# Attention output turned by VectorE 32×32 block transposes, an on-chip DMA regroup and a GpSimd residual add, in place of TensorE transposes through PSUM

A Trainium2 kernel in raw Bass, reviewed for correctness before it was run.

## The reference

~~~python
import numpy as np
import jax
import jax.numpy as jnp
def _softmax(x, axis=-1):
    return jax.nn.softmax(x, axis=axis)
def _gelu(x):
    return jax.nn.gelu(x, approximate=True)
def _silu(x):
    return jax.nn.silu(x)
def _sigmoid(x):
    return jax.nn.sigmoid(x)
def _layernorm(x, axis=-1, eps=1e-5):
    m = jnp.mean(x, axis=axis, keepdims=True)
    v = jnp.var(x, axis=axis, keepdims=True)
    return (x - m) / jnp.sqrt(v + eps)
def _scatter_add(tgt, idx, src, axis=0):
    return tgt.at[idx].add(src)
def _segment_sum(src, seg, n):
    return jax.ops.segment_sum(src, seg, n)
kernel_name = 'mk_conv_preact_d1_conv_nchw256_61aab5'
def setup_inputs(seed: int = 0):
    np.random.seed(seed)
    _w = jnp.asarray
    def _rec_inputs():
        import jax
        import jax.numpy as jnp
        _gk = jax.random.key(seed)
        x = -0.0002928 + 1 * jax.random.normal(jax.random.fold_in(_gk, 1), (4, 256, 64, 64), jnp.float32)
        return x
    x = _rec_inputs()
    def _L0_conv_setup():
        import jax, jax.numpy as jnp
        import numpy as np
        B, C, H, W = (4, 256, 64, 64)
        CQ = C // 4
        key = jax.random.key(seed)
        k1, k2, k3, k4, k5 = jax.random.split(key, 5)
        x = jax.random.normal(k1, (B, C, H, W), dtype=jnp.float32)
        Wq = jax.random.normal(k2, (CQ, C), dtype=jnp.float32) * (1.0 / np.sqrt(C))
        Wk = jax.random.normal(k3, (CQ, C), dtype=jnp.float32) * (1.0 / np.sqrt(C))
        Wv = jax.random.normal(k4, (C, C), dtype=jnp.float32) * (1.0 / np.sqrt(C))
        gamma = jax.random.normal(k5, (1,), dtype=jnp.float32)
        return {'x': x, 'Wq': Wq, 'Wk': Wk, 'Wv': Wv, 'gamma': gamma}
    _L0_conv_all = _L0_conv_setup()
    _L0_conv_in = {k: v for k, v in _L0_conv_all.items() if k in ('Wq', 'Wk', 'Wv', 'gamma', )}
    del _L0_conv_all
    return {
        "x": x,
        "L0_conv_Wq": _L0_conv_in["Wq"],
        "L0_conv_Wk": _L0_conv_in["Wk"],
        "L0_conv_Wv": _L0_conv_in["Wv"],
        "L0_conv_gamma": _L0_conv_in["gamma"],
    }
def reference(x, L0_conv_Wq, L0_conv_Wk, L0_conv_Wv, L0_conv_gamma):
    import jax
    import jax.numpy as jnp
    def _L0_conv_ref(x, Wq, Wk, Wv, gamma):
        import jax, jax.numpy as jnp
        import numpy as np
        B, C, H, W = (4, 256, 64, 64)
        CQ = C // 4
        size = x.shape
        xf = x.reshape(size[0], size[1], -1)
        f = jnp.einsum('qc,bcn->bqn', Wq, xf)
        g = jnp.einsum('qc,bcn->bqn', Wk, xf)
        h = jnp.einsum('vc,bcn->bvn', Wv, xf)
        scores = jnp.einsum('bqn,bqm->bnm', f, g)
        beta = jax.nn.softmax(scores, axis=1)
        o = jnp.einsum('bvn,bnm->bvm', h, beta)
        out = gamma[0] * o + xf
        return out.reshape(size)
    def _gn(v, G=32, eps=1e-5):
        B_, C_, H_, W_ = v.shape
        g = v.reshape(B_, G, C_ // G, H_, W_)
        m = jnp.mean(g, axis=(2, 3, 4), keepdims=True)
        s = jnp.var(g, axis=(2, 3, 4), keepdims=True)
        return ((g - m) / jnp.sqrt(s + eps)).reshape(v.shape)
    def _ln_c(v, eps=1e-6):
        m = jnp.mean(v, axis=1, keepdims=True)
        s = jnp.var(v, axis=1, keepdims=True)
        return (v - m) / jnp.sqrt(s + eps)
    def _ln_t(v, eps=1e-5):
        m = jnp.mean(v, axis=-1, keepdims=True)
        s = jnp.var(v, axis=-1, keepdims=True)
        return (v - m) / jnp.sqrt(s + eps)
    def _to_tokens(v):
        B_, C_, H_, W_ = v.shape
        return v.reshape(B_, C_, H_ * W_).transpose(0, 2, 1)
    def _from_tokens(t, like):
        B_, C_, H_, W_ = like.shape
        return t.transpose(0, 2, 1).reshape(B_, C_, H_, W_)
    x = x + _L0_conv_ref(_gn(x), L0_conv_Wq, L0_conv_Wk, L0_conv_Wv, L0_conv_gamma)
    return x
_drawn_inputs = setup_inputs
def setup_inputs(seed=0):
    import zlib
    import numpy as np
    out = dict(_drawn_inputs(seed))
    spreads = {}
    factors = {}
    for name, (base, spread) in spreads.items():
        noise = np.random.default_rng([zlib.crc32(name.encode()), seed]).standard_normal(out[name].shape)
        drawn = base * np.exp(spread * noise) if base else spread * noise
        out[name] = jnp.asarray(drawn.astype(out[name].dtype))
    for name, factor in factors.items():
        out[name] = (out[name] * factor).astype(out[name].dtype)
    return out
~~~

## The kernel before

This version passed the check below.

~~~python
import concourse.bass as bass
from concourse import mybir
from contextlib import ExitStack
def groupnorm_attention(nc, x, wqT, wkT, wvT, gamma, out):
    f32, f16, i32 = mybir.dt.float32, mybir.dt.float16, mybir.dt.int32
    ALU, ACT, AX = mybir.AluOpType, mybir.ActivationFunctionType, mybir.AxisListType
    BATCH, C, N = x.shape
    P = 128
    H = C // P
    CQ = wqT.shape[1]
    M = 256
    CPB = N // M
    K = BATCH * CPB
    T = N // P
    GT = 4
    G = T // GT
    GW = GT * M
    MB2 = M // P
    RING = 4
    FGW = 512
    NFG = N // FGW
    NPC = 4
    PC = N // NPC
    VW = C + 2 + C
    VL0 = C + 2
    GN = 8
    NG = 32 // GN
    EPS = 1e-5
    SHIFT = 8.0
    RSQRT_GUESS = 0x5F3759DF
    COEF = 22
    COEF_VAR = 10
    SUB_LEAD = 4
    EXP_LEAD = 3
    FG_FIRST = CPB - 3
    V_FIRST = CPB - 1
    STAT_FIRST = 1
    VARS_AT = 5
    ROOTS_AT = 6
    NORM_FIRST = 7
    assert 2 * CQ == P and C == H * P and G == NFG == 8 and MB2 == 2 and CPB == 16
    FG_AT = {(FG_FIRST, 3 + i): i for i in range(5)} | {(FG_FIRST + 1, 3 + i): 5 + i for i in range(3)}
    V_AT = {(V_FIRST, 3 + i): i for i in range(4)}
    V_LATE = {(0, 3 + i): 4 + i for i in range(4)}
    xv = x.rearrange("b (h p) n -> b p h n", p=P)
    ov = out.rearrange("b (h p) n -> b p h n", p=P)
    with ExitStack() as ctx:
        def sb(name, shape, dt):
            return ctx.enter_context(nc.sbuf_tensor(name, shape, dt))
        def sem(name):
            return ctx.enter_context(nc.semaphore(name))
        F1 = sb("F1", [P, N], f16)
        G1 = sb("G1", [P, N], f16)
        GL = sb("GL", [P, N], f16)
        V = sb("V", [P, T * VW], f16)
        XH = sb("XH", [P, H, N], f16)
        XL = sb("XL", [P, H, N], f16)
        wqk = sb("wqk", [P, H, P], f32)
        wv = sb("wv", [P, H, C], f32)
        wqkh = sb("wqkh", [P, H, P], f16)
        wqkl = sb("wqkl", [P, H, P], f16)
        wvh = sb("wvh", [P, H, C], f16)
        wvl = sb("wvl", [P, H, C], f16)
        gam = sb("gam", [P, 1], f32)
        ident = sb("ident", [P, P], f32)
        SC = sb("SC", [P, 2 * T * M], f32)
        x0 = SC[:, T * M:2 * T * M].rearrange("p (h n) -> p h n", h=H)
        PH = sb("PH", [P, RING, GW], f16)
        PL = sb("PL", [P, RING, GW], f16)
        OSB = sb("OSB", [P, MB2, C], f32)
        RES = sb("RES", [P, 2, H, M], f32)
        xin = sb("xin", [P, H, PC], f32)
        xres = sb("xres", [P, H, M], f32)
        MX = sb("MX", [P, 2 * M], f32)
        mxc = sb("mxc", [P, MB2], f32)
        rden = sb("rden", [P, MB2], f32)
        stats = sb("stats", [P, H, NPC * 2, 6], f32)
        mv = sb("mv", [P, H, 2], f32)
        cm = sb("cm", [P, 32], f32)
        cv = sb("cv", [P, 32], f32)
        tm = sb("tm", [P, NG, GN], f32)
        tv = sb("tv", [P, NG, GN], f32)
        gmean = sb("gmean", [P, NG], f32)
        gvar = sb("gvar", [P, NG], f32)
        gr = sb("gr", [P, NG], f32)
        gt = sb("gt", [P, NG], f32)
        bm = sb("bm", [P, NG, GN], f32)
        br = sb("br", [P, NG, GN], f32)
        nmean = sb("nmean", [P, 32], f32)
        nrstd = sb("nrstd", [P, 32], f32)
        rscale = sb("rscale", [P, 2, H], f32)
        rbias = sb("rbias", [P, 2, H], f32)
        O = ctx.enter_context(nc.psum_tensor("O", [P, 2, MB2, 512], f32))
        S = ctx.enter_context(nc.psum_tensor("S", [P, GW], f32))
        XM = ctx.enter_context(nc.psum_tensor("XM", [P, 512], f32))
        MB = ctx.enter_context(nc.psum_tensor("MB", [P, 512], f32))
        w_in = sem("w_in")
        x0_in = [sem(f"x0_in{i}") for i in range(NPC)]
        xin_in = sem("xin_in")
        xres_in = sem("xres_in")
        out_stored = [sem("out_stored0"), sem("out_stored1")]
        consts = sem("consts")
        w_split = sem("w_split")
        w_hi = sem("w_hi")
        xin_read = sem("xin_read")
        x0_measured = sem("x0_measured")
        coef_step = sem("coef_step")
        coefs_ready = sem("coefs_ready")
        res_coefs = sem("res_coefs")
        xn_ready = sem("xn_ready")
        xh_ready = sem("xh_ready")
        xl_ready = [sem("xl_ready0"), sem("xl_ready1")]
        fg_ready = sem("fg_ready")
        fg_hi = sem("fg_hi")
        fg_done = sem("fg_done")
        v_ready = sem("v_ready")
        v_hi = sem("v_hi")
        v_done = sem("v_done")
        s_ready = sem("s_ready")
        s_stored = sem("s_stored")
        s_maxed = sem("s_maxed")
        mx_turned = sem("mx_turned")
        mxc_ready = sem("mxc_ready")
        mb_ready = sem("mb_ready")
        sub_ready = sem("sub_ready")
        exp_done = sem("exp_done")
        pl_ready = sem("pl_ready")
        weighed = sem("weighed")
        rden_ready = sem("rden_ready")
        osb_ready = sem("osb_ready")
        ot_ready = sem("ot_ready")
        res_ready = sem("res_ready")
        out_ready = sem("out_ready")
        block = ctx.enter_context(nc.Block())
        def sc(s):
            k, g = divmod(s, G)
            first = (k % 2) * T * M + g * GW
            return SC[:, first:first + GW]
        def piece(p):
            return slice(p * PC, (p + 1) * PC)
        def late_values(k, g):
            b, j = divmod(k, CPB)
            if (j, g) in V_AT and b + 1 < BATCH:
                return (b + 1) * G + V_AT[j, g]
            if (j, g) in V_LATE and b > 0:
                return b * G + V_LATE[j, g]
            return None
        def next_fg(k, g):
            b, j = divmod(k, CPB)
            if (j, g) in FG_AT and b + 1 < BATCH:
                return (b + 1) * NFG + FG_AT[j, g]
            return None
        @block.sync
        def _(sp):
            for q in range(NPC):
                sp.dma_start(x0[:, :, piece(q)], xv[0, :, :, piece(q)]).then_inc(x0_in[q], 16)
            sp.dma_start(wqk[:, :, 0:CQ], wqT.rearrange("(h p) q -> p h q", p=P)).then_inc(w_in, 16)
            sp.dma_start(wqk[:, :, CQ:P], wkT.rearrange("(h p) q -> p h q", p=P)).then_inc(w_in, 16)
            sp.dma_start(wv[:, :, :], wvT.rearrange("(h p) v -> p h v", p=P)).then_inc(w_in, 16)
            sp.dma_start(gam[:, :], gamma).then_inc(w_in, 16)
            def residual_input(k):
                b, j = divmod(k, CPB)
                sp.dma_start(xres[:, :, :], xv[b, :, :, j * M:(j + 1) * M]).then_inc(xres_in, 16)
            def store(k):
                b, j = divmod(k, CPB)
                sp.wait_ge(out_ready, k + 1)
                sp.dma_start(ov[b, :, :, j * M:(j + 1) * M], RES[:, k % 2, :, :]).then_inc(out_stored[k % 2], 16)
            def load(b, p):
                sp.dma_start(xin[:, :, :], xv[b, :, :, piece(p)]).then_inc(xin_in, 16)
            residual_input(0)
            for k in range(K):
                b, j = divmod(k, CPB)
                if k > 0:
                    store(k - 1)
                if k + 1 < K:
                    sp.wait_ge(res_ready, k + 1)
                    residual_input(k + 1)
                if b + 1 < BATCH:
                    p = j - STAT_FIRST + 1
                    if 0 <= p < NPC:
                        if p > 0:
                            sp.wait_ge(xin_read, b * NPC + p)
                        elif b > 0:
                            sp.wait_ge(xl_ready[1], NPC * (b + 1))
                            sp.wait_ge(xl_ready[0], NPC * (b + 1))
                        load(b + 1, p)
                    p = j - NORM_FIRST + 1
                    if j == STAT_FIRST + NPC - 1:
                        sp.wait_ge(xin_read, (b + 1) * NPC)
                        load(b + 1, 0)
                    elif 0 < p < NPC:
                        sp.wait_ge(xl_ready[1], NPC * (b + 1) + p)
                        load(b + 1, p)
            store(K - 1)
            for parity in range(2):
                sp.wait_ge(out_stored[parity], 16 * K // 2)
        @block.gpsimd
        def _(pool):
            pool.memset(V[:, :].rearrange("p (t w) -> p t w", w=VW)[:, :, C:C + 1], 1.0).then_inc(consts, 1)
            pool.memset(ident[:, :], 0.0).then_inc(consts, 1)
            pool.wait_ge(consts, 2)
            pool.affine_select(out=ident[:, :], in_=ident[:, :], compare_op=ALU.not_equal, fill=1.0,
                               base=0, pattern=[[-1, P]], channel_multiplier=1).then_inc(consts, 1)
            for q in range(NPC):
                pool.wait_ge(xh_ready, 2 * q + 2)
                pool.tensor_tensor(XL[:, 1, piece(q)], x0[:, 1, piece(q)], XH[:, 1, piece(q)],
                                   ALU.subtract).then_inc(xl_ready[1], 1)
            def low_weights(s):
                pool.wait_ge(exp_done, s + 1)
                pool.tensor_tensor(PL[:, s % RING, :], sc(s), PH[:, s % RING, :], ALU.subtract).then_inc(pl_ready, 1)
            def residual(k):
                b = k // CPB
                pool.wait_ge(res_coefs, b + 1)
                pool.wait_ge(xres_in, 16 * (k + 1))
                if k >= 2:
                    pool.wait_ge(out_stored[k % 2], 16 * (k // 2))
                for h in range(H):
                    r = pool.tensor_scalar(RES[:, k % 2, h, :], xres[:, h, :], rscale[:, b % 2, h:h + 1],
                                           rbias[:, b % 2, h:h + 1], ALU.mult, ALU.add)
                r.then_inc(res_ready, 1)
            def low_input(b, p):
                for h in range(H):
                    pool.wait_ge(xh_ready, 2 * (NPC * b + p) + h + 1)
                    pool.tensor_tensor(XL[:, h, piece(p)], xin[:, h, :], XH[:, h, piece(p)],
                                       ALU.subtract).then_inc(xl_ready[h], 1)
            for s in range(EXP_LEAD):
                low_weights(s)
            for n in range(K * G):
                k, g = divmod(n, G)
                b, j = divmod(k, CPB)
                if n + EXP_LEAD < K * G:
                    low_weights(n + EXP_LEAD)
                if g == 4:
                    residual(k)
                if g == 6 and b + 1 < BATCH and NORM_FIRST <= j < NORM_FIRST + NPC:
                    low_input(b + 1, j - NORM_FIRST)
        @block.tensor
        def _(pe):
            mm = nc.tensor.matmul
            def project_fg(u, o):
                b, i = divmod(u, NFG)
                for h in range(H):
                    pe.wait_ge(xl_ready[h], b * NPC + i // 2 + 1)
                n = slice(i * FGW, (i + 1) * FGW)
                for h in range(H):
                    mm(o, wqkh[:, h, :], XH[:, h, n], start=h == 0, stop=False)
                    mm(o, wqkl[:, h, :], XH[:, h, n], start=False, stop=False)
                    m = mm(o, wqkh[:, h, :], XL[:, h, n], start=False, stop=h == H - 1)
                m.then_inc(fg_ready, 1)
            def project_v(u, pair):
                g = u % G
                for i in range(GT):
                    t = g * GT + i
                    o = O[:, pair, i // 2, (i % 2) * C:(i % 2 + 1) * C]
                    for h in range(H):
                        xh, xl = XH[:, h, t * P:(t + 1) * P], XL[:, h, t * P:(t + 1) * P]
                        mm(o, xh, wvh[:, h, :], start=h == 0, stop=False)
                        mm(o, xh, wvl[:, h, :], start=False, stop=False)
                        m = mm(o, xl, wvh[:, h, :], start=False, stop=h == H - 1)
                m.then_inc(v_ready, 1)
            def scores(q):
                k, g = divmod(q, G)
                cols = slice((k % CPB) * M, (k % CPB + 1) * M)
                if q > 0:
                    pe.wait_ge(s_stored, q)
                for i in range(GT):
                    f = F1[:, (g * GT + i) * P:(g * GT + i + 1) * P]
                    mm(S[:, i * M:(i + 1) * M], f, G1[:, cols], start=True, stop=False)
                    m = mm(S[:, i * M:(i + 1) * M], f, GL[:, cols], start=False, stop=True)
                m.then_inc(s_ready, 1)
            def weigh(n):
                k, g = divmod(n, G)
                pe.wait_ge(pl_ready, n + 1)
                for i in range(GT):
                    t = g * GT + i
                    vh = V[:, t * VW:t * VW + C + 1]
                    vl = V[:, t * VW + VL0:t * VW + VL0 + C]
                    for m in range(MB2):
                        o = O[:, k % 2, m, :]
                        cols = slice(i * M + m * P, i * M + (m + 1) * P)
                        mm(o[:, 0:C + 1], PH[:, n % RING, cols], vh, start=t == 0, stop=False)
                        mm(o[:, 0:C], PH[:, n % RING, cols], vl, start=False, stop=False)
                        w = mm(o[:, 0:C + 1], PL[:, n % RING, cols], vh, start=False, stop=t == T - 1)
                w.then_inc(weighed, 1)
            def turn_maxima(c, bank):
                pe.wait_ge(s_maxed, 2 * G * (c + 1))
                for m in range(MB2):
                    for half in range(2):
                        r = nc.tensor.transpose(bank[:, m * M + half * P:m * M + (half + 1) * P],
                                                MX[:, half * M + m * P:half * M + (m + 1) * P], ident[:, :])
                r.then_inc(mx_turned, 1)
            def spread_maxima(c):
                pe.wait_ge(mxc_ready, c + 1)
                if c > 0:
                    pe.wait_ge(sub_ready, c * G)
                for m in range(MB2):
                    r = nc.tensor.transpose(MB[:, m * P:(m + 1) * P], mxc[:, m:m + 1].to_broadcast([P, P]),
                                            ident[:, :])
                r.then_inc(mb_ready, 1)
            def turn_output(k):
                pe.wait_ge(osb_ready, MB2 * (k + 1))
                for h in range(H):
                    for m in range(MB2):
                        r = nc.tensor.transpose(O[:, k % 2, 0, h * M + m * P:h * M + (m + 1) * P],
                                                OSB[:, m, h * P:(h + 1) * P], ident[:, :])
                r.then_inc(ot_ready, 1)
            pe.wait_ge(consts, 3)
            pe.wait_ge(w_split, 2)
            for i in range(NFG + 3):
                if i < NFG:
                    if i >= 4:
                        pe.wait_ge(fg_done, i - 3)
                    project_fg(i, O[:, i // 2 % 2, i % 2, :])
                if i >= 3:
                    pe.wait_ge(fg_done, i - 2)
                    scores(i - 3)
            for g in range(G):
                scores(G + g)
                if g == 1:
                    turn_maxima(0, O[:, 0, 1, :])
                    pe.wait_ge(mxc_ready, 1)
                if g == 3:
                    spread_maxima(0)
                if g >= 2:
                    pe.wait_ge(v_done, g - 1 if g < G - 1 else g)
                project_v(g, (g + 1) % 2 if g < G - 1 else 1)
            for n in range(K * G):
                k, g = divmod(n, G)
                b = k // CPB
                if g == 4 and k + 1 < K:
                    spread_maxima(k + 1)
                if k + 2 < K:
                    nb, i = divmod(k + 2, CPB)
                    if i == 0:
                        pe.wait_ge(fg_done, nb * NFG + g + 1)
                    scores(n + 2 * G)
                if g == 2:
                    if k > 0:
                        turn_output(k - 1)
                    elif k == 0:
                        pe.wait_ge(v_done, G)
                    if k + 1 < K:
                        turn_maxima(k + 1, O[:, (k + 1) % 2, 1, :])
                u = next_fg(k, g)
                if u is not None:
                    pe.wait_ge(out_ready, k)
                    pe.wait_ge(mxc_ready, k + 2)
                    pe.wait_ge(fg_done, u - 1)
                    project_fg(u, O[:, (k + 1) % 2, u % 2, :])
                u = late_values(k, g)
                if u is not None:
                    pe.wait_ge(out_ready, k)
                    pe.wait_ge(mxc_ready, k + 2)
                    pe.wait_ge(v_done, u)
                    project_v(u, (k + 1) % 2)
                if g == 0:
                    if k >= 2:
                        pe.wait_ge(out_ready, k - 1)
                    pe.wait_ge(mxc_ready, k + 1)
                    if k % CPB in (FG_FIRST + 1, FG_FIRST + 2):
                        pe.wait_ge(fg_done, min(b + 1, BATCH - 1) * NFG + (5 if k % CPB == FG_FIRST + 1 else 8))
                if g == 0 and k % CPB == 0:
                    pe.wait_ge(v_done, b * G + len(V_AT) if b else G - 1)
                if g == 0 and k % CPB == 1:
                    pe.wait_ge(v_done, (b + 1) * G)
                if b > 0 and k % CPB == 0 and g >= len(V_AT):
                    pe.wait_ge(v_done, b * G + g + 1)
                weigh(n)
            turn_output(K - 1)
        @block.scalar
        def _(act):
            def store(q):
                act.wait_ge(s_ready, q + 1)
                if q >= 2 * G:
                    act.wait_ge(pl_ready, q - 2 * G + 1)
                nc.scalar.activation(sc(q), S[:, :], ACT.Copy).then_inc(s_stored, 1)
            def exps(s):
                act.wait_ge(sub_ready, s + 1)
                if s >= RING:
                    act.wait_ge(weighed, s - RING + 1)
                nc.scalar.activation(PH[:, s % RING, :], sc(s), ACT.Exp, bias=SHIFT)
                nc.scalar.activation(sc(s), sc(s), ACT.Exp, bias=SHIFT).then_inc(exp_done, 1)
            def round_fg(u, o):
                n = slice(u % NFG * FGW, (u % NFG + 1) * FGW)
                act.wait_ge(fg_ready, u + 1)
                nc.scalar.copy(F1[0:CQ, n], o[0:CQ, :])
                nc.scalar.copy(G1[CQ:P, n], o[CQ:P, :])
                nc.scalar.copy(G1[0:CQ, n], o[CQ:P, :]).then_inc(fg_hi, 1)
            def round_v(u, pair):
                first = u % G * GT * VW
                vh = V[:, first:first + GT * VW].rearrange("p (t w) -> p t w", w=VW)[:, :, 0:C]
                act.wait_ge(v_ready, u + 1)
                nc.scalar.copy(vh, O[:, pair, :, :].rearrange("p m (t c) -> p (m t) c", c=C)).then_inc(v_hi, 1)
            act.wait_ge(w_in, 64)
            nc.scalar.copy(wqkh[:, :, :], wqk[:, :, :])
            nc.scalar.copy(wvh[:, :, :], wv[:, :, :]).then_inc(w_hi, 1)
            for q in range(NPC):
                act.wait_ge(xn_ready, q + 1)
                for h in range(H):
                    nc.scalar.copy(XH[:, h, piece(q)], x0[:, h, piece(q)]).then_inc(xh_ready, 1)
            for i in range(NFG + 3):
                if i < NFG:
                    round_fg(i, O[:, i // 2 % 2, i % 2, :])
                if i >= 3:
                    store(i - 3)
            for g in range(G):
                if g == 0:
                    for h in range(H):
                        act.wait_ge(xl_ready[h], NPC)
                store(G + g)
                round_v(g, (g + 1) % 2 if g < G - 1 else 1)
                if g >= G - EXP_LEAD:
                    exps(g - G + EXP_LEAD)
            for n in range(K * G):
                k, g = divmod(n, G)
                b, j = divmod(k, CPB)
                if k + 2 < K:
                    store(n + 2 * G)
                u = next_fg(k, g)
                if u is not None:
                    round_fg(u, O[:, (k + 1) % 2, u % 2, :])
                u = late_values(k, g)
                if u is not None:
                    round_v(u, (k + 1) % 2)
                if n + EXP_LEAD < K * G:
                    exps(n + EXP_LEAD)
                if g == 6 and b + 1 < BATCH and NORM_FIRST <= j < NORM_FIRST + NPC:
                    p = j - NORM_FIRST
                    act.wait_ge(xn_ready, (b + 1) * NPC + p + 1)
                    for h in range(H):
                        nc.scalar.copy(XH[:, h, piece(p)], xin[:, h, :]).then_inc(xh_ready, 1)
        @block.vector
        def _(dve):
            ve = nc.vector
            def stepper(n, before):
                done = [before]
                def step(ins):
                    done[0] += 1
                    ins.then_inc(coef_step, 1)
                    dve.wait_ge(coef_step, n * COEF + done[0])
                return step, done
            def group_variances(n):
                step, done = stepper(n, 0)
                for h in range(H):
                    last = ve.bn_aggr(mv[:, h, :], stats[:, h, :, :].rearrange("p a b -> p (a b)"))
                step(last)
                ve.tensor_copy(cm[:, 0:H], mv[:, :, 0])
                step(ve.tensor_copy(cv[:, 0:H], mv[:, :, 1]))
                flat = "p a b -> p (a b)"
                ve.transpose(tm[:, :, :].rearrange(flat), cm[:, :])
                step(ve.transpose(tv[:, :, :].rearrange(flat), cv[:, :]))
                step(ve.tensor_reduce(gmean[:, :], tm[:, :, :], axis=AX.X, op=ALU.add))
                step(ve.tensor_scalar(gmean[:, :], gmean[:, :], 1.0 / GN, None, ALU.mult))
                spread = gmean[:, :].unsqueeze(2).to_broadcast([P, NG, GN])
                ve.tensor_copy(bm[:, :, :], spread)
                step(ve.tensor_tensor(tm[:, :, :], tm[:, :, :], spread, ALU.subtract))
                step(ve.tensor_tensor(tm[:, :, :], tm[:, :, :], tm[:, :, :], ALU.mult))
                step(ve.tensor_tensor(tv[:, :, :], tv[:, :, :], tm[:, :, :], ALU.add))
                step(ve.tensor_reduce(gvar[:, :], tv[:, :, :], axis=AX.X, op=ALU.add))
                step(ve.tensor_scalar(gvar[:, :], gvar[:, :], 1.0 / GN, EPS, ALU.mult, ALU.add))
                assert done[0] == COEF_VAR
            def inverse_roots(n):
                step, done = stepper(n, COEF_VAR)
                flat = "p a b -> p (a b)"
                step(ve.tensor_scalar(gt[:, :].bitcast(i32), gvar[:, :].bitcast(i32), 1, None,
                                      ALU.logical_shift_right))
                step(ve.tensor_scalar(gr[:, :].bitcast(i32), gt[:, :].bitcast(i32), -1.0, float(RSQRT_GUESS),
                                      ALU.mult, ALU.add))
                for _ in range(3):
                    step(ve.scalar_tensor_tensor(gt[:, :], gr[:, :], -0.5, gr[:, :], ALU.mult, ALU.mult))
                    step(ve.tensor_tensor(gt[:, :], gt[:, :], gvar[:, :], ALU.mult))
                    step(ve.scalar_tensor_tensor(gr[:, :], gt[:, :], 1.5, gr[:, :], ALU.add, ALU.mult))
                ve.transpose(nmean[:, :], bm[:, :, :].rearrange(flat))
                step(ve.tensor_copy(br[:, :, :], gr[:, :].unsqueeze(2).to_broadcast([P, NG, GN])))
                assert done[0] == COEF
                ve.transpose(nrstd[:, :], br[:, :, :].rearrange(flat)).then_inc(coefs_ready, 1)
                dve.wait_ge(coefs_ready, n + 1)
                ve.tensor_scalar(rscale[:, n % 2, :], nrstd[:, 0:H], 1.0, None, ALU.add)
                ve.scalar_tensor_tensor(rbias[:, n % 2, :], nmean[:, 0:H], -1.0, nrstd[:, 0:H],
                                        ALU.mult, ALU.mult).then_inc(res_coefs, 1)
            def normalise(buf, h):
                return ve.tensor_scalar(buf, buf, nmean[:, h:h + 1], nrstd[:, h:h + 1], ALU.subtract, ALU.mult)
            def maximum(q, half):
                g = q % G
                part = sc(q)[:, half * 2 * M:(half + 1) * 2 * M]
                if half == 0:
                    dve.wait_ge(s_stored, q + 1)
                if q > 0 or half > 0:
                    dve.wait_ge(s_maxed, 2 * q + half)
                if g == 0 and half == 0:
                    ve.tensor_copy(XM[:, :], part).then_inc(s_maxed, 1)
                    return
                if g == G - 1 and half == 1:
                    if q >= 2 * G:
                        dve.wait_ge(mx_turned, q // G)
                    ve.tensor_tensor(MX[:, :], part, XM[:, :], ALU.max).then_inc(s_maxed, 1)
                else:
                    ve.tensor_tensor(XM[:, :], part, XM[:, :], ALU.max).then_inc(s_maxed, 1)
            def column_maxima(c, bank):
                dve.wait_ge(mx_turned, c + 1)
                if c > 0:
                    dve.wait_ge(mb_ready, c)
                ve.tensor_reduce(mxc[:, :], bank.rearrange("p (m n) -> p m n", m=MB2), axis=AX.X,
                                 op=ALU.max).then_inc(mxc_ready, 1)
            def subtract(s):
                k = s // G
                dve.wait_ge(mb_ready, k + 1)
                tile = sc(s).rearrange("p (i m) -> p i m", i=GT)
                ve.tensor_tensor(tile, tile, MB[:, 0:M].unsqueeze(1).to_broadcast([P, GT, M]),
                                 ALU.subtract).then_inc(sub_ready, 1)
            def low_fg(u, o):
                n = slice(u % NFG * FGW, (u % NFG + 1) * FGW)
                dve.wait_ge(fg_hi, u + 1)
                ve.tensor_tensor(F1[CQ:P, n], o[0:CQ, :], F1[0:CQ, n], ALU.subtract)
                ve.tensor_tensor(GL[0:CQ, n], o[CQ:P, :], G1[CQ:P, n], ALU.subtract)
                ve.tensor_tensor(GL[CQ:P, n], o[CQ:P, :], G1[CQ:P, n], ALU.subtract).then_inc(fg_done, 1)
            def low_v(u, pair):
                first = u % G * GT * VW
                group = V[:, first:first + GT * VW].rearrange("p (t w) -> p t w", w=VW)
                dve.wait_ge(v_hi, u + 1)
                ve.tensor_tensor(group[:, :, VL0:VL0 + C], O[:, pair, :, :].rearrange("p m (t c) -> p (m t) c", c=C),
                                 group[:, :, 0:C], ALU.subtract).then_inc(v_done, 1)
            def divide(k):
                dve.wait_ge(weighed, (k + 1) * G)
                ve.reciprocal(rden[:, :], O[:, k % 2, :, C]).then_inc(rden_ready, 1)
            def scale_output(k):
                dve.wait_ge(rden_ready, k + 1)
                if k > 0:
                    dve.wait_ge(ot_ready, k)
                for m in range(MB2):
                    ve.tensor_scalar(OSB[:, m, :], O[:, k % 2, m, 0:C], rden[:, m:m + 1], gam[:, :],
                                     ALU.mult, ALU.mult).then_inc(osb_ready, 1)
            def add_residual(k):
                dve.wait_ge(res_ready, k + 1)
                dve.wait_ge(ot_ready, k + 1)
                ve.tensor_tensor(RES[:, k % 2, :, :], O[:, k % 2, 0, :].rearrange("p (h m) -> p h m", h=H),
                                 RES[:, k % 2, :, :], ALU.add).then_inc(out_ready, 1)
            ve.memset(cm[:, :], 0.0)
            ve.memset(cv[:, :], 1.0)
            for q in range(NPC):
                dve.wait_ge(x0_in[q], 16)
                for a in range(2 * q, 2 * q + 2):
                    for h in range(H):
                        last = ve.bn_stats(stats[:, h, a, :], x0[:, h, a * 512:(a + 1) * 512])
            last.then_inc(x0_measured, 1)
            dve.wait_ge(x0_measured, 1)
            group_variances(0)
            inverse_roots(0)
            for q in range(NPC + 1):
                if q < NPC:
                    for h in range(H):
                        last = normalise(x0[:, h, piece(q)], h)
                    last.then_inc(xn_ready, 1)
                if q > 0:
                    dve.wait_ge(xh_ready, 2 * q)
                    ve.tensor_tensor(XL[:, 0, piece(q - 1)], x0[:, 0, piece(q - 1)], XH[:, 0, piece(q - 1)],
                                     ALU.subtract).then_inc(xl_ready[0], 1)
                if q == 0:
                    dve.wait_ge(w_hi, 1)
                    ve.tensor_tensor(wqkl[:, :, :], wqk[:, :, :], wqkh[:, :, :], ALU.subtract).then_inc(w_split, 1)
                    ve.tensor_tensor(wvl[:, :, :], wv[:, :, :], wvh[:, :, :], ALU.subtract).then_inc(w_split, 1)
            for i in range(NFG + 3):
                if i < NFG:
                    low_fg(i, O[:, i // 2 % 2, i % 2, :])
                if i >= 3:
                    maximum(i - 3, 0)
                    maximum(i - 3, 1)
            for g in range(G):
                if g == 1:
                    column_maxima(0, O[:, 0, 1, :])
                if g < G - 1:
                    maximum(G + g, 0)
                low_v(g, (g + 1) % 2 if g < G - 1 else 1)
                if g < G - 1:
                    maximum(G + g, 1)
                if g >= G - SUB_LEAD:
                    subtract(g - G + SUB_LEAD)
            for n in range(K * G):
                k, g = divmod(n, G)
                b, j = divmod(k, CPB)
                q = n + 2 * G - 1
                if q < K * G:
                    maximum(q, 0)
                if g == 0 and k > 0:
                    divide(k - 1)
                if n + SUB_LEAD < K * G:
                    subtract(n + SUB_LEAD)
                if g == 0 and k > 0:
                    scale_output(k - 1)
                if q < K * G:
                    maximum(q, 1)
                if g == 2:
                    if k + 1 < K:
                        column_maxima(k + 1, O[:, (k + 1) % 2, 1, :])
                    if k > 0:
                        add_residual(k - 1)
                u = next_fg(k, g)
                if u is not None:
                    low_fg(u, O[:, (k + 1) % 2, u % 2, :])
                u = late_values(k, g)
                if u is not None:
                    low_v(u, (k + 1) % 2)
                if g == 5 and b + 1 < BATCH:
                    if STAT_FIRST <= j < STAT_FIRST + NPC:
                        p = j - STAT_FIRST
                        dve.wait_ge(xin_in, 16 * (2 * NPC * b + p + 1))
                        for a in range(2):
                            for h in range(H):
                                last = ve.bn_stats(stats[:, h, 2 * p + a, :], xin[:, h, a * 512:(a + 1) * 512])
                        last.then_inc(xin_read, 1)
                    if j == VARS_AT:
                        dve.wait_ge(xin_read, (b + 1) * NPC)
                        group_variances(b + 1)
                    if j == ROOTS_AT:
                        inverse_roots(b + 1)
                    if NORM_FIRST <= j < NORM_FIRST + NPC:
                        p = j - NORM_FIRST
                        dve.wait_ge(xin_in, 16 * (2 * NPC * b + NPC + p + 1))
                        for h in range(H):
                            last = normalise(xin[:, h, :], h)
                        last.then_inc(xn_ready, 1)
            divide(K - 1)
            scale_output(K - 1)
            add_residual(K - 1)
def kernel(**inputs):
    import numpy as np
    import concourse.bacc as bacc
    from concourse.bass_utils import run_bass_kernel_spmd
    f32 = mybir.dt.float32
    x = np.ascontiguousarray(inputs["x"])
    b, c, hh, ww = x.shape
    arrays = {
        "x": x.reshape(b, c, hh * ww),
        "wqT": np.ascontiguousarray(np.transpose(inputs["L0_conv_Wq"])),
        "wkT": np.ascontiguousarray(np.transpose(inputs["L0_conv_Wk"])),
        "wvT": np.ascontiguousarray(np.transpose(inputs["L0_conv_Wv"])),
        "gamma": np.ascontiguousarray(np.broadcast_to(np.asarray(inputs["L0_conv_gamma"]).reshape(1, 1), (128, 1))),
    }
    nc = bacc.Bacc("TRN2", target_bir_lowering=False, num_devices=1)
    args = [nc.dram_tensor(n, a.shape, f32, kind="ExternalInput").ap() for n, a in arrays.items()]
    out = nc.dram_tensor("out", (b, c, hh * ww), f32, kind="ExternalOutput").ap()
    groupnorm_attention(nc, *args, out)
    r = run_bass_kernel_spmd(nc, [arrays], core_ids=[0])
    return r.results[0]["out"].reshape(b, c, hh, ww)
~~~

## The change

The change takes the per-chunk output transpose off TensorE and frees the `O` banks earlier. VectorE transposes the scaled output `OSB` in 32×32 blocks into `OT`. Sixteen small SBUF-to-SBUF DMAs per chunk move the blocks to their channel partitions in `ATT`, and GpSimd adds `ATT` to the residual in `RES`. TensorE then waits for `osb_ready` instead of `out_ready` before it reuses a pair of `O` banks, and the last chunk keeps the old TensorE and VectorE path to shorten the tail.

~~~diff
--- before.py
+++ after.py
@@ -24,8 +24,10 @@
     VW = C + 2 + C
     VL0 = C + 2
     GN = 8
     NG = 32 // GN
+    QP = 32
+    NQ = P // QP
     EPS = 1e-5
     SHIFT = 8.0
     RSQRT_GUESS = 0x5F3759DF
     COEF = 22
@@ -67,8 +69,10 @@
         x0 = SC[:, T * M:2 * T * M].rearrange("p (h n) -> p h n", h=H)
         PH = sb("PH", [P, RING, GW], f16)
         PL = sb("PL", [P, RING, GW], f16)
         OSB = sb("OSB", [P, MB2, C], f32)
+        OT = sb("OT", [P, H, MB2, NQ, QP], f32)
+        ATT = sb("ATT", [P, H, MB2, NQ, QP], f32)
         RES = sb("RES", [P, 2, H, M], f32)
         xin = sb("xin", [P, H, PC], f32)
         xres = sb("xres", [P, H, M], f32)
         MX = sb("MX", [P, 2 * M], f32)
@@ -128,8 +132,10 @@
         weighed = sem("weighed")
         rden_ready = sem("rden_ready")
         osb_ready = sem("osb_ready")
         ot_ready = sem("ot_ready")
+        osb_turned = sem("osb_turned")
+        att_in = [sem(f"att_in{i}") for i in range(NQ)]
         res_ready = sem("res_ready")
         out_ready = sem("out_ready")
         block = ctx.enter_context(nc.Block())
         def sc(s):
@@ -164,14 +170,23 @@
             def store(k):
                 b, j = divmod(k, CPB)
                 sp.wait_ge(out_ready, k + 1)
                 sp.dma_start(ov[b, :, :, j * M:(j + 1) * M], RES[:, k % 2, :, :]).then_inc(out_stored[k % 2], 16)
+            def regroup(k):
+                sp.wait_ge(osb_turned, k + 1)
+                if k > 0:
+                    sp.wait_ge(out_ready, k)
+                for q in range(NQ):
+                    for i in range(NQ):
+                        sp.dma_start(ATT[q * QP:(q + 1) * QP, :, :, i, :],
+                                     OT[i * QP:(i + 1) * QP, :, :, q, :]).then_inc(att_in[q], 16)
             def load(b, p):
                 sp.dma_start(xin[:, :, :], xv[b, :, :, piece(p)]).then_inc(xin_in, 16)
             residual_input(0)
             for k in range(K):
                 b, j = divmod(k, CPB)
                 if k > 0:
+                    regroup(k - 1)
                     store(k - 1)
                 if k + 1 < K:
                     sp.wait_ge(res_ready, k + 1)
                     residual_input(k + 1)
@@ -217,8 +232,15 @@
                 for h in range(H):
                     r = pool.tensor_scalar(RES[:, k % 2, h, :], xres[:, h, :], rscale[:, b % 2, h:h + 1],
                                            rbias[:, b % 2, h:h + 1], ALU.mult, ALU.add)
                 r.then_inc(res_ready, 1)
+            def add_attention(k):
+                for q in range(NQ):
+                    pool.wait_ge(att_in[q], 16 * NQ * (k + 1))
+                pool.wait_ge(res_ready, k + 1)
+                flat = "p h m q n -> p (h m q n)"
+                r = RES[:, k % 2, :, :].rearrange("p h n -> p (h n)")
+                pool.tensor_tensor(r, r, ATT[:, :, :, :, :].rearrange(flat), ALU.add).then_inc(out_ready, 1)
             def low_input(b, p):
                 for h in range(H):
                     pool.wait_ge(xh_ready, 2 * (NPC * b + p) + h + 1)
                     pool.tensor_tensor(XL[:, h, piece(p)], xin[:, h, :], XH[:, h, piece(p)],
@@ -231,8 +253,10 @@
                 if n + EXP_LEAD < K * G:
                     low_weights(n + EXP_LEAD)
                 if g == 4:
                     residual(k)
+                if g == 5 and k > 0:
+                    add_attention(k - 1)
                 if g == 6 and b + 1 < BATCH and NORM_FIRST <= j < NORM_FIRST + NPC:
                     low_input(b + 1, j - NORM_FIRST)
         @block.tensor
         def _(pe):
@@ -334,29 +358,27 @@
                     if i == 0:
                         pe.wait_ge(fg_done, nb * NFG + g + 1)
                     scores(n + 2 * G)
                 if g == 2:
-                    if k > 0:
-                        turn_output(k - 1)
-                    elif k == 0:
+                    if k == 0:
                         pe.wait_ge(v_done, G)
                     if k + 1 < K:
                         turn_maxima(k + 1, O[:, (k + 1) % 2, 1, :])
                 u = next_fg(k, g)
                 if u is not None:
-                    pe.wait_ge(out_ready, k)
+                    pe.wait_ge(osb_ready, MB2 * k)
                     pe.wait_ge(mxc_ready, k + 2)
                     pe.wait_ge(fg_done, u - 1)
                     project_fg(u, O[:, (k + 1) % 2, u % 2, :])
                 u = late_values(k, g)
                 if u is not None:
-                    pe.wait_ge(out_ready, k)
+                    pe.wait_ge(osb_ready, MB2 * k)
                     pe.wait_ge(mxc_ready, k + 2)
                     pe.wait_ge(v_done, u)
                     project_v(u, (k + 1) % 2)
                 if g == 0:
                     if k >= 2:
-                        pe.wait_ge(out_ready, k - 1)
+                        pe.wait_ge(osb_ready, MB2 * (k - 1))
                     pe.wait_ge(mxc_ready, k + 1)
                     if k % CPB in (FG_FIRST + 1, FG_FIRST + 2):
                         pe.wait_ge(fg_done, min(b + 1, BATCH - 1) * NFG + (5 if k % CPB == FG_FIRST + 1 else 8))
                 if g == 0 and k % CPB == 0:
@@ -525,15 +547,22 @@
                 ve.reciprocal(rden[:, :], O[:, k % 2, :, C]).then_inc(rden_ready, 1)
             def scale_output(k):
                 dve.wait_ge(rden_ready, k + 1)
                 if k > 0:
-                    dve.wait_ge(ot_ready, k)
+                    dve.wait_ge(osb_turned, k)
                 for m in range(MB2):
                     ve.tensor_scalar(OSB[:, m, :], O[:, k % 2, m, 0:C], rden[:, m:m + 1], gam[:, :],
                                      ALU.mult, ALU.mult).then_inc(osb_ready, 1)
+            def turn_blocks(k):
+                dve.wait_ge(osb_ready, MB2 * (k + 1))
+                if k > 0:
+                    for q in range(NQ):
+                        dve.wait_ge(att_in[q], 16 * NQ * k)
+                ve.transpose(OT[:, :, :, :, :].rearrange("p h m q n -> p h m (q n)"),
+                             OSB[:, :, :].rearrange("p m (h c) -> p h m c", h=H)).then_inc(osb_turned, 1)
             def add_residual(k):
                 dve.wait_ge(res_ready, k + 1)
-                dve.wait_ge(ot_ready, k + 1)
+                dve.wait_ge(ot_ready, 1)
                 ve.tensor_tensor(RES[:, k % 2, :, :], O[:, k % 2, 0, :].rearrange("p (h m) -> p h m", h=H),
                                  RES[:, k % 2, :, :], ALU.add).then_inc(out_ready, 1)
             ve.memset(cm[:, :], 0.0)
             ve.memset(cv[:, :], 1.0)
@@ -588,13 +617,12 @@
                 if g == 0 and k > 0:
                     scale_output(k - 1)
                 if q < K * G:
                     maximum(q, 1)
-                if g == 2:
-                    if k + 1 < K:
-                        column_maxima(k + 1, O[:, (k + 1) % 2, 1, :])
-                    if k > 0:
-                        add_residual(k - 1)
+                if g == 1 and k > 0:
+                    turn_blocks(k - 1)
+                if g == 2 and k + 1 < K:
+                    column_maxima(k + 1, O[:, (k + 1) % 2, 1, :])
                 u = next_fg(k, g)
                 if u is not None:
                     low_fg(u, O[:, (k + 1) % 2, u % 2, :])
                 u = late_values(k, g)
~~~

## The check

The check is the build for the chip, then a run in the instruction-level simulator with its race detector on. The run must end, and the outputs must be finite and agree with the reference within bounds. The ways it can end:

A. it passes
B. a data race: two accesses to the same memory (SBUF, PSUM or DRAM) that nothing orders, a PSUM bank conflict among them
C. a semaphore race: a wait that different increments can meet, or an increment or clear that is not ordered with a wait and can change what the wait sees
D. deadlock or hang: instructions wait on each other for ever, whether the build finds the cycle, the simulator stops, or the run times out
E. NaN or inf turns up in an output or on the way
F. wrong values: finite, but they differ from the reference by more than the check allows
G. a read of memory that was never written or still holds another tile's data, or an access out of bounds
H. the build refuses the kernel: no space, an operand or instruction that the hardware rules do not allow, or a check of the builder such as low-precision accumulation
I. the chip stops the program with an error

## The review, before the run

**Layout.** The block transpose gives `OT[32i+a, h, m, q, b] = OSB[32i+b, m, 128h+32q+a]`. `regroup` copies `OT[i-block, :, :, q, :]` to `ATT[q-block, :, :, i, :]`. Channel 32q+a then holds position 128m+32i+b, which is the flat order of `RES[:, k % 2]`. The sixteen destinations are disjoint and cover `ATT`, so nothing unwritten is read. The data stays fp32.

**Space and operands.** The tensors sum to about 203,000 bytes per partition, under the roughly 208 KiB that the Trainium skill's SBUF page calls usable. The transpose has three free dimensions on each side. The earlier calls were flat, so a builder objection is possible but unlikely.

**PSUM `O`.** `turn_output(k - 1)` used to supply the `osb_ready` wait ahead of `turn_maxima(k + 1, ...)`. Now only `s_maxed >= 2*G*(k+2)` stands there. That last increment is `maximum(8k+15, 1)`, which VectorE issues at (k, g=0) after `scale_output(k - 1)`, so the read of the bank is finished. The waits `osb_ready, MB2 * k` and `MB2 * (k - 1)` cover the last output read (`scale_output`) of the pair before `project_fg`, `project_v` and `weigh`. Safe.

**`OSB`, `OT`, `ATT`.**
- `scale_output(k)` waits for `osb_turned >= k`.
- `turn_blocks(k)` waits for `att_in[q] >= 64k`, so the DMA reads of `OT` have ended.
- `regroup(k)` waits for `out_ready >= k`, so `ATT` has been consumed.

All safe.

**`att_in`.** Each semaphore gets 4 × 16 = 64 per chunk, 4032 in total. Both waiters ask for whole rounds, and the next round starts only after `osb_turned` and `out_ready`. No partial count is used.

**`RES`, `rscale`, `rbias`.** `residual(k)` waits for the store of chunk k-2, and `add_attention` waits on `res_ready` as GpSimd's own read-after-write guard. VectorE no longer waits on `res_ready` in the loop. `inverse_roots` still follows the old GpSimd reads through `pl_ready`, `weighed` and `divide`.

**Deadlock.** `add_attention(k-1)` at GpSimd (k, 5) needs `regroup(k-1)`, the first action of SP trip k. Trip k-1 needs GpSimd up to (k-1, 6) and VectorE up to (k-1, 5). No cycle was found.

**`out_ready`, the least trusted place.** It now has two producers. GpSimd increments it for chunks 0 to 62 in `add_attention`, and VectorE increments it for chunk 63 in `add_residual(K - 1)`. SP executes `sp.wait_ge(out_ready, k + 1)` with value 63 before storing chunk 62.

That wait is sound only if GpSimd's 63rd increment must precede VectorE's. What VectorE waits for before its increment:
- `weighed >= 512` needs `pl_ready` 512, which comes from `low_weights(511)` at GpSimd n=508.
- `res_ready >= 64` comes from `residual(63)`, also at n=508 (g == 4). Of the stores, that call waits only for that of chunk 61, hence `out_ready` 62.
- `ot_ready >= 1` comes from TensorE's `turn_output(63)`, which waits on `osb_ready` 128.
- `osb_turned >= 63` is VectorE's own. Besides VectorE's own `osb_ready`, `turn_blocks(62)` waits only for `att_in` 64·62.

`add_attention(62)` runs at GpSimd n=509 (g == 5), after both GpSimd steps in this list. It also waits for the chunk-62 regroup, which nothing in VectorE's tail waits for. TensorE no longer waits on `out_ready` at all.

So 62 GpSimd increments plus VectorE's one can satisfy the wait for 63. SP could then store `RES[:, 0]` for chunk 62 without the attention term. In ordinary timing GpSimd probably wins, so the values would be right, but no wait enforces it. `xl_ready[0]` also has two producers, yet its GpSimd increments follow VectorE's through `xn_ready` and `xh_ready`. No such chain exists here. A detector that checks semaphores should report two unordered increments that can each meet one wait.

Chances: A 17%, B 7%, C 64%, D 2%, E 1%, F 2%, G 1%, H 5%, I 1%.

Forecast: C

## The result

The version failed with a semaphore race.

~~~text
SemaphoreRace: DVE (I-31593) increments semaphore 146:out_ready from 63 to 64 and is not ordered after SP (I-1494)'s wait for it >= 63, which can be met by Pool (I-3282) (incremented it to 63) and also by this update: on hardware the wait may pass after either.
~~~

## The repair

A later version passed the same check. Against the failing version:

~~~diff
--- before.py
+++ after.py
@@ -137,6 +137,7 @@
         att_in = [sem(f"att_in{i}") for i in range(NQ)]
         res_ready = sem("res_ready")
         out_ready = sem("out_ready")
+        last_ready = sem("last_ready")
         block = ctx.enter_context(nc.Block())
         def sc(s):
             k, g = divmod(s, G)
@@ -169,7 +170,10 @@
                 sp.dma_start(xres[:, :, :], xv[b, :, :, j * M:(j + 1) * M]).then_inc(xres_in, 16)
             def store(k):
                 b, j = divmod(k, CPB)
-                sp.wait_ge(out_ready, k + 1)
+                if k == K - 1:
+                    sp.wait_ge(last_ready, 1)
+                else:
+                    sp.wait_ge(out_ready, k + 1)
                 sp.dma_start(ov[b, :, :, j * M:(j + 1) * M], RES[:, k % 2, :, :]).then_inc(out_stored[k % 2], 16)
             def regroup(k):
                 sp.wait_ge(osb_turned, k + 1)
@@ -563,7 +567,7 @@
                 dve.wait_ge(res_ready, k + 1)
                 dve.wait_ge(ot_ready, 1)
                 ve.tensor_tensor(RES[:, k % 2, :, :], O[:, k % 2, 0, :].rearrange("p (h m) -> p h m", h=H),
-                                 RES[:, k % 2, :, :], ALU.add).then_inc(out_ready, 1)
+                                 RES[:, k % 2, :, :], ALU.add).then_inc(last_ready, 1)
             ve.memset(cm[:, :], 0.0)
             ve.memset(cv[:, :], 1.0)
             for q in range(NPC):
~~~

## Which parts matter

Each of these was run through the same check:

- only the part of the repair at lines 140 to 140 (from `block = ctx.enter_context(nc.Block())`) of the failing version: failed with a semaphore race, as before
- the repair without its part at lines 172 to 172 (from `sp.wait_ge(out_ready, k + 1)`) of the failing version: deadlocked ("DeadlockException: Deadlock detected! / simulate(): machine quiescent with 5 timeline(s) still parked — deadlock: /   core 0 I-1496: parked on SemWait { wait: SyncWait { sync_type: semaphore, id: 146, ant_name: Some("out_ready"), wait_mode: sem_ge_imm, wait_value: Some(64), wait_reg: None }, receive_overhead_ns: 0 }")
- the repair without its part at lines 566 to 566 (from `RES[:, k % 2, :, :], ALU.add).then_inc(out_ready, 1)`) of the failing version: failed with a semaphore race, as before

## Why

The fault is that `out_ready` has two producers. GpSimd's new `add_attention` ends in `ALU.add).then_inc(out_ready, 1)` and runs for chunks 0 to 62, because the loop calls `add_attention(k - 1)` for k = 1 to 63. VectorE's only remaining call, `add_residual(K - 1)`, also ends in `.then_inc(out_ready, 1)`. The total is 63 + 1 = 64.

SP waits for a bare total. In trip k = 63, `regroup(62)` asks for 62 and `store(62)` asks for 63 through `sp.wait_ge(out_ready, k + 1)`. After the loop, `store(63)` asks for 64. `regroup(63)` is never called, so the wait for 63 in the message is the one in `store(62)`.

That wait should mean that `add_attention(62)` has finished. It can also be met by 62 GpSimd increments plus VectorE's one, because nothing holds VectorE's increment back until GpSimd's 63rd:

- `weighed` 512 needs `low_weights(511)`, which GpSimd issues at n = 508.
- `res_ready` 64 comes from `residual(63)`, also at n = 508.
- `ot_ready` 1 comes from `turn_output(63)`, whose one wait is for `osb_ready` 128.
- `osb_turned` 63 is VectorE's own, and `turn_blocks(62)` waits for VectorE's own `osb_ready` and for the regroup DMAs up to chunk 61, not for those of chunk 62.

`add_attention(62)` stands at n = 509, behind both GpSimd steps in this list. It also waits for the chunk-62 regroup DMAs, which VectorE's tail never waits for. In the simulated run GpSimd came first: the message says Pool incremented the semaphore to 63 and DVE from 63 to 64. The tool objects because nothing orders DVE's increment after SP's wait for 63.

The wait for 64 was sound, since it needs both producers. The shared count spoilt the wait before it.

The repair gives VectorE's final add its own semaphore. `last_ready` has one increment and one wait, `sp.wait_ge(last_ready, 1)` for `k == K - 1`. `out_ready` is left with GpSimd as sole producer, so 63 can only mean that `add_attention(62)` is done. This cures the fault, because the early store is no longer possible.

The runs show how the parts divide the work:

- Moving the increment at line 566 is what removes the race. With that part left out, the race returned. In that variant `last_ready` also has no producer, so `store(63)` would hang, but the failure reported was the race.
- The changed wait at line 172 is needed to go with it. With that part left out, SP's wait in `store(63)`, after the loop, asks for `out_ready` 64. The matching producer, VectorE's last add, now posts `last_ready`, so `out_ready` stops at 63. The tool printed exactly that park on 64. It counted five parked timelines; the message as printed here names this one.
- The declaration alone changes nothing. The other two parts need its name; the repair without it was not run.

The transposes, the regroup DMAs, `att_in` and the PSUM waits are the same in the passing version, so they did not have to change to cure this failure.

The evidence does not settle whether a wait by VectorE on `out_ready` 63 before its final add would also satisfy the tool. That would order the two increments, but the message asks for order after SP's wait. It was not run.

## On a chip

It could do harm: if VectorE's increment landed first, SP could store `RES[:, 0]` for chunk 62 before the attention was fully added, giving finite but wrong values in those columns. This rests on the code, on the tool's words "on hardware the wait may pass after either", and on the Trainium skill's page on the architecture, which says that engines run in parallel and synchronise only through semaphores. The simulated order was the harmless one, and nothing shown says how often a chip would take the other.

## The review in hindsight

The review was right, and named the exact wait, both producers and the value 63. The deciding step was asking whether "GpSimd's 63rd increment must precede VectorE's" and then listing the waits on VectorE's path to its increment that could enforce it. Each ended at GpSimd n=508 or earlier, or at the DMAs of chunk 61, while `add_attention(62)` stands at n=509.

It also kept apart two questions that are easily merged. It judged that GpSimd would probably win in ordinary timing, so that the values would be right, and still forecast a semaphore race because no wait enforces the order. The message bears this out: Pool reached 63 first, and the run was refused all the same.

The comparison with `xl_ready[0]` was a useful control. That semaphore also has two producers, but a chain through `xn_ready` and `xh_ready` orders them.

## What to carry to other kernels

When a change moves most trips of a step to another engine and leaves the last trip on the old one, check every semaphore that both versions increment. For each wait below the final total, ask whether increments from the other producer can fill the count, and look for a chain of waits that forbids it. If there is none, the wait does not say which producer met it. The repair that passed here gave the second producer its own semaphore; the increment and its wait had to move together, since moving the increment alone deadlocked here and moving the wait alone left the race.
